# A change to a kernel

A Trainium2 kernel in raw Bass. Each change is traced through the code before it is run; then its result is given, and at the end why.

## The inputs

The reference program's inputs, by name, type and shape:

~~~text
x: float32 [64, 32, 256]
ctx_1024: float32 [64, 257, 256]
mask_BxS2_bk0: bool [64, 257]
L0_xattn_rms_scale: float32 [256]
L0_xattn_q_w: float32 [4, 256, 64]
L0_xattn_kv_w: float32 [2, 1, 256, 64]
L0_xattn_out_w: float32 [4, 64, 256]
L0_attn_Wq: float32 [256, 256]
L0_attn_Wk: float32 [256, 256]
L0_attn_Wv: float32 [256, 256]
L0_attn_Wo: float32 [256, 256]
L0_attn_qn_w: float32 [16]
L0_attn_kn_w: float32 [16]
L0_ffn_Wg: float32 [256, 8]
L0_ffn_W1: float32 [8, 256, 512]
L0_ffn_W2: float32 [8, 512, 256]
L1_xattn_Wq_c: float32 [256, 256]
L1_xattn_bq_c: float32 [256]
L1_xattn_Wk_s: float32 [256, 256]
L1_xattn_bk_s: float32 [256]
L1_xattn_Wv_s: float32 [256, 256]
L1_xattn_bv_s: float32 [256]
L1_xattn_Wq_s: float32 [256, 256]
L1_xattn_bq_s: float32 [256]
L1_xattn_Wk_c: float32 [256, 256]
L1_xattn_bk_c: float32 [256]
L1_xattn_Wv_c: float32 [256, 256]
L1_xattn_bv_c: float32 [256]
L1_xattn_Wg: float32 [256, 512]
L1_xattn_bg: float32 [256]
L1_attn_Q_w: float32 [16, 256, 64]
L1_attn_Q_b: float32 [16, 64]
L1_attn_K_w: float32 [16, 256, 64]
L1_attn_K_b: float32 [16, 64]
L1_attn_V_w: float32 [16, 256, 64]
L1_attn_V_b: float32 [16, 64]
L1_attn_O_w: float32 [16, 64, 256]
L1_attn_O_b: float32 [256]
L1_ffn_Wr: float32 [256, 8]
L1_ffn_br: float32 [8]
L1_ffn_W_up: float32 [4, 256, 682]
L1_ffn_b_up: float32 [4, 682]
L1_ffn_W_down: float32 [8, 682, 256]
L1_ffn_b_down: float32 [8, 256]
L2_xattn_tab_g: float32 [256]
L2_xattn_tab_b: float32 [256]
L2_xattn_vid_g: float32 [256]
L2_xattn_vid_b: float32 [256]
L2_xattn_Wq: float32 [256, 768]
L2_xattn_Wk: float32 [256, 768]
L2_xattn_Wv: float32 [256, 768]
L2_xattn_q_g: float32 [768]
L2_xattn_q_b: float32 [768]
L2_xattn_k_g: float32 [768]
L2_xattn_k_b: float32 [768]
L2_xattn_Wo: float32 [768, 256]
L2_xattn_bo: float32 [256]
L2_attn_norm_g: float32 [256]
L2_attn_norm_b: float32 [256]
L2_attn_Wq: float32 [256, 1024]
L2_attn_Wkv: float32 [256, 2048]
L2_attn_q_scale: float32 [64]
L2_attn_k_scale: float32 [64]
L2_attn_null_kv: float32 [16, 4, 64]
L2_attn_Wout: float32 [1024, 256]
L2_ffn_w1_w: float32 [1024, 256]
L2_ffn_w1_s: float32 [1024]
L2_ffn_w2_w: float32 [1024, 256]
L2_ffn_w2_s: float32 [1024]
L2_ffn_h1_w: float32 [1024, 1024]
L2_ffn_h1_s: float32 [1024]
L2_ffn_h2_w: float32 [1024, 1024]
L2_ffn_h2_s: float32 [1024]
L2_ffn_w3_w: float32 [256, 1024]
L2_ffn_w3_s: float32 [256]
L3_xattn_Wq: float32 [256, 256]
L3_xattn_bq: float32 [256]
L3_xattn_Wk: float32 [256, 256]
L3_xattn_bk: float32 [256]
L3_xattn_Wv: float32 [256, 256]
L3_xattn_bv: float32 [256]
L3_xattn_Wo: float32 [256, 256]
L3_xattn_bo: float32 [256]
L3_attn_Wq: float32 [1024, 256]
L3_attn_Wk: float32 [1024, 256]
L3_attn_Wv: float32 [1024, 256]
L3_attn_Wo: float32 [256, 1024]
L3_attn_bo: float32 [256]
L3_ffn_packed_weight: int32 [16384]
L3_ffn_weight_scale: float32 [1]
L3_ffn_bias: float32 [256]
~~~

## The kernel

This version passes the check below. Parts that the changes do not touch are left out, as marked.

~~~python
from contextlib import ExitStack
import numpy as np
import concourse.bass as bass
from concourse import mybir
ALU = mybir.AluOpType
ACT = mybir.ActivationFunctionType
AX = mybir.AxisListType
F32 = mybir.dt.float32
F32R = mybir.dt.float32r
I32 = mybir.dt.int32
U8 = mybir.dt.uint8
BF16 = mybir.dt.bfloat16
# ... lines 13 to 27 left out
class Sig:
    def __init__(self, sem, unit):
        self.sem, self.unit, self.n, self.base = sem, unit, 0, 0
    def up(self):
        self.n += self.unit
        return self.sem, self.unit
    def at(self, k):
        return self.sem, self.base + k * self.unit
    def back(self, k):
        return self.sem, self.n - k * self.unit
    def now(self):
        return self.sem, self.n
class Waits:
    def __init__(self, e):
        self.e, self.past = e, {}
    def wait_ge(self, value):
        sem, n = value
        if n > self.past.get(sem.num, 0):
            self.past[sem.num] = n
            self.e.wait_ge(sem, n)
class Banks:
    def __init__(self, banks):
        self.banks, self.order, self.place = banks, [], {}
    def take(self, key):
        n = len(self.order)
        self.order.append(key)
        self.place[key] = self.banks[n % len(self.banks)]
        return self.place[key], self.order[n - len(self.banks)] if n >= len(self.banks) else None
    def of(self, key):
        return self.place[key]
def ticks(n, stages, order):
    lag = {k: k[0] if isinstance(k, tuple) else k for k in order}
    for t in range(n + max(lag.values())):
        for k in order:
            if k in stages and 0 <= t - lag[k] < n:
                stages[k](t - lag[k])
class Kern:
    def __init__(self, nc, ctx, A, out):
# ... lines 66 to 72 stand in the diff
        self.cols, self.mvc = T("cols", [128, NCOL]), T("mvc", [128, 64, 2, 2])
        self.rms1 = T("rms1", [128, 2])
        self.big = ctx.enter_context(nc.psum_tensor("psum", [128, 4096], F32))
        self.bank = [self.big[:, 512 * i:512 * (i + 1)] for i in range(8)]
        for name in ("x", "stat", "stat_parts", "dve_step", "pool_step"):
            self.sig(name, lasting=True)
        self.sig("cols", 16, lasting=True)
        self.block = ctx.enter_context(nc.Block())
# ... lines 81 to 86 stand in the diff
                self.sigs[name] = Sig(self.ctx.enter_context(self.nc.semaphore(f"{self.tag}_{name}")), unit)
                self.made += not lasting
            else:
# ... lines 90 to 98 left out
    def col(self, name, c=None):
        o, n = CAT[name]
        return self.cols[:, o:o + n] if c is None else self.cols[:, o + c:o + c + 1]
    def w(self, e):
        key = str(e.engine)
        if key not in self.waits:
# ... lines 105 to 118 left out
def load_rows(e, sig, ap, dram, split=2):
    K, M = dram.shape
    c = max(1, K // 128)
    src = dram.rearrange("(c p) m -> p c m", c=c)
    for cc in range(0, c, split):
        load(e, sig, ap[:, cc:cc + split, :], src[:, cc:cc + split, :])
def matmuls(e, out, pairs, start=True, stop=True, skip=False):
# ... lines 126 to 151 stand in the diff
                t.then_inc(*self.ps.up())
    def pool(self, e, w):
        K, step = self.K, self.K.sig("pool_step")
        a, b = 1.0, self.EPS
        if self.second is not None:
            a, b = 1.0 + self.second[0], self.EPS * self.second[0]
        for g in range(4):
            sl = slice(4 * g, 4 * g + 4)
            w.wait_ge(K.sig("stat").at(4 * g + 4 if self.first else 4 * g - 12))
# ... lines 161 to 163 left out
    def dve(self, e, w):
        K = self.K
# ... lines 166 to 168 left out
        def apply(g):
            w.wait_ge(self.rs.at(g + 1))
            for i in range(4 * g, 4 * g + 4):
                e.tensor_scalar(K.xn[:, i, :], K.x[:, i, :], K.mv[:, i, 0:1], K.rs[:, i:i + 1], ALU.subtract,
                                ALU.mult).then_inc(*self.xn.up())
# ... lines 174 to 180 stand in the diff
                e.tensor_scalar(o, z, gain[:, 0:1], 0.0 if offset is None else offset[:, 0:1], ALU.mult,
                                ALU.add).then_inc(*self.dv.up())
        ticks(4, {0: apply, 1: evict}, [0, 1])
    def act(self, e, w):
        K = self.K
# ... lines 186 to 192 stand in the diff
                e.activation(o, z, ACT.Identity, scale=gain[:, 1:2],
                             bias=0.0 if offset is None else offset[:, 1:2]).then_inc(*self.ac.up())
def statistics(K, e, w, i):
# ... lines 196 to 216 left out
def l0_xattn(K):
    A, S, L = K.A, K.sig, K.landing
    ident, ones, negh, cols, rms1, bank = K.ident, K.ones, K.negh, K.cols, K.rms1, K.bank
    x, xn, xT, mvc, mv, rs = K.x, K.xn, K.xT, K.mvc, K.mv, K.rs
    with ExitStack() as sc:
        T = lambda name, shape, dt=F32: K.tile(name, shape, dt, sc)
        wq, wkv, wo = T("wq", [128, 2, 256]), T("wkv", [128, 2, 128]), T("wo", [128, 2, 256])
# ... lines 224 to 235 left out
        P, PT = [T(f"P{k}", [128, 384]) for k in range(2)], [T(f"PT{k}", [128, 384]) for k in range(2)]
        sm, stc, rr = T("sm", [128, 64, 4]), T("stc", [128, 2, 2, 6]), T("rr", [128, 64, 2])
        oT = [T(f"oT{k}", [128, 2, 128]) for k in range(2)]
# ... lines 239 to 241 left out
        tok, full, row = [[L(f"{n}{k}") for k in range(4)] for n in ("ctx_tok", "ctx_in", "mask_row")]
# ... lines 243 to 250 left out
        p_turn, PT_ok, o_ps, o_low, o_high, o_turn, oT_ok, y_ps = (S("p_turned"), S("PT"), S("o_ps"), S("o_low"),
# ... lines 252 to 254 left out
        mark = {}
# ... lines 256 to 311 left out
        def pe(e):
# ... lines 313 to 318 left out
            def take(key):
                z, prev = banks.take(key)
                if prev:
                    freed(prev)
                return z
# ... lines 324 to 495 left out
        def dve(e):
# ... lines 497 to 563 left out
            def scale(b):
# ... lines 565 to 578 left out
        def act(e):
# ... lines 580 to 584 left out
            def evict(g):
                w.wait_ge(folded.at(1))
                for c in range(2):
                    w.wait_ge(n_turn.at(2 * g + c + 1))
                    e.activation(xT[:, c, g * 512:(g + 1) * 512], norm_bank(g, c), ACT.Copy, scale=rms1[:, c:c + 1]).then_inc(*xT_ok.up())
# ... lines 590 to 600 left out
            e.activation(vt[:], z[0:64, 64:128], ACT.Copy, scale=mvt[:, 3:4]).then_inc(*t_v.up())
            e.activation(tmp[:, 0, :], z[0:64, 0:64], ACT.Copy, scale=mvt[:, 3:4]).then_inc(*t_v.up())
# ... lines 603 to 619 left out
            def keysT(b):
# ... lines 621 to 624 left out
                copy_act(e, kT[b % 4][0:64, 0:256], bank[1][0:64, 0:256]).then_inc(*kT_ok.up())
# ... lines 626 to 631 left out
            def probsT(b):
# ... lines 633 to 635 left out
                copy_act(e, PT[b % 2][:], bank[4][:, 0:384]).then_inc(*PT_ok.up())
            def scale(b):
# ... lines 638 to 646 left out
            def outT(b):
# ... lines 648 to 651 left out
                if i >= 2:
                    w.wait_ge(y_ps.at(i - 1))
                copy_act(e, oT[i % 2][:], bank[7][:, 0:256].rearrange("p (c t) -> p c t", c=2)).then_inc(*oT_ok.up())
            ticks(64, {2: keys, 4: keysT, 6: power, 7: probsT, 8: scale, 9: outT}, [9, 2, 4, 6, 7, 8])
# ... lines 656 to 662 stand in the diff
        self.loaded = None
        self.nch, self.rows = 16 * hd // 128, 128 // hd
        self.off = 2 if nulls is not None else 0
# ... lines 666 to 672 stand in the diff
        o, c = (0, 256) if self.shared else (self.rows, 0)
        self.s_bank, self.o_bank = K.bank[0:self.rows], [b[:, c:c + self.nch * 32] for b in K.bank[o:o + 4]]
        self.rest = K.bank[4:8] if self.shared else K.bank[6:8]
        self.s_all = K.big[:, 0:512 * self.rows].rearrange("p (r c) -> p r c", r=self.rows)[:, :, 0:self.nch * self.nk] \
            .rearrange("p r (c k) -> p r c k", c=self.nch)
        self.o_all = K.big[:, 512 * o:512 * o + 2048].rearrange("p (j c) -> p j c", j=4)[:, :, c:c + self.nch * 32] \
# ... lines 679 to 681 left out
        self.o_ps, self.o_act, self.o_dve, self.y_ps, self.x_bias = S("o_ps"), S("oT"), S("oT_dve"), S("y_ps"), S("x_bias")
# ... lines 683 to 687 left out
    def pe(self, e, w, banks, ready):
        p, hd, nch, R = self.p, self.hd, self.nch, self.rows
        def scores(i):
# ... lines 691 to 693 left out
            if self.shared and i >= 5:
                w.wait_ge(self.o_act.at(i - 4))
                w.wait_ge(self.o_dve.at(i - 4))
# ... lines 697 to 703 left out
        def constant(i):
            w.wait_ge(self.loaded)
            w.wait_ge(self.PT_ok.at(i + 1))
            if i >= 1:
                w.wait_ge(self.o_act.at(i))
                w.wait_ge(self.o_dve.at(i))
# ... lines 710 to 714 left out
        def values(i):
            v, PT, null = ready(w, i)[2], self.PT[i % 2], self.nulls is not None
            w.wait_ge(self.PT_ok.at(i + 1))
            if i >= 1:
                w.wait_ge(self.o_act.at(i))
                w.wait_ge(self.o_dve.at(i))
            if self.shared:
                w.wait_ge(self.s_read.at(min(i + 5, 16)))
            for ch in range(nch):
                for j in range(4):
                    for par in range(R):
                        s, b = slice(32 * j, 32 * j + 32), ch * R + par
                        t = e.matmul(self.o_bank[j][par * hd:(par + 1) * hd, ch * 32:ch * 32 + 32], v[s, b * hd:(b + 1) * hd],
                                     PT[s, par * nch + ch, :], start=not null, stop=True, skip_group_check=null)
            t.then_inc(*self.o_ps.up())
        def project(i):
            z, prev = banks.take(("y", i))
            if prev is not None:
# ... lines 733 to 739 stand in the diff
        def bias(i):
            w.wait_ge(row[1])
            e.tensor_tensor(x[:, i, :], x[:, i, :], row[0], ALU.add).then_inc(*self.x_bias.up())
        return {self.p + 2: bias} if self.biased else {}
    def dve(self, e, w, banks):
# ... lines 745 to 765 left out
        def divide(i):
# ... lines 767 to 770 left out
            if self.eps:
                e.tensor_scalar(m1, m1, self.eps, None, ALU.add).then_inc(*step.up())
# ... lines 773 to 779 left out
            if self.nulls is not None:
                e.transpose(self.PnT[i % 2][:], s[:, :, 0:2])
            e.transpose(self.PT[i % 2][:], s[:, :, off:nk]).then_inc(*self.PT_ok.up())
        def outT(i):
# ... lines 784 to 791 stand in the diff
                w.wait_ge(self.x_bias.at(i + 1))
            add_x(self.K, e, i, banks.of(("y", i))[:, 0:256])
        return {p: top, p + 3: divide, p + 4: outT, p + 5: total}
    def act(self, e, w, banks):
        p, NS = self.p, self.NS
        def power(i):
            P = self.P[i % NS][:]
            w.wait_ge(self.sub.at(i + 1))
            if self.mask is not None:
                e.activation(P, P, ACT.Exp).then_inc(*self.exps.up())
            else:
                e.activation(P, P, ACT.Exp, scale=self.scale).then_inc(*self.exps.up())
        def outT(i):
# ... lines 805 to 811 stand in the diff
    if K.sig("x").at(0)[1]:
        w.wait_ge(K.sig("x").at(0))
def l0_attn(K):
    A, S, L, xT = K.A, K.sig, K.landing, K.xT
    with ExitStack() as sc:
        T = lambda name, shape, dt=F32: K.tile(name, shape, dt, sc)
        wqk, wv, wo = T("wqk", [128, 2, 512]), T("wv", [128, 2, 256]), T("wo", [128, 4, 256])
# ... lines 819 to 821 left out
        wt, norm = L("weights"), Norm(K)
        at = SelfAttention(K, sc, 32, 4, wo, scale=0.25)
        qk_in, v_ok, qT_ok, qk_turn, qk_ps = S("qk"), S("v"), S("qT"), S("qk_turned"), S("qk_ps")
        sq_ok, ms_ok, rs_ok, qk_ok, zero = S("qk_sq"), S("qk_ms"), S("qk_rs"), S("qk_norm"), S("qkv_zero")
        mark, pstep = {}, S("pool_step")
# ... lines 827 to 837 left out
        def pe(e):
# ... lines 839 to 843 left out
            def p1(i):
                norm.ready(w, i // 4)
                w.wait_ge(mark["w"])
                for what, wt_ in (("qk", wqk), ("v", wv)):
                    z, prev = banks.take((what, i))
                    if prev:
                        w.wait_ge(freed(prev))
                    z = z[:, 0:256] if what == "v" else z
                    matmuls(e, z, [(xT[:, c, i * 128:(i + 1) * 128], wt_[:, c, :]) for c in range(2)]).then_inc(*qk_ps.up())
            def p2(i):
                flat = qk[i % 4][:].rearrange("p (c h) d -> p c (h d)", c=8)
                w.wait_ge(qk_ok.at(i + 1))
                for m in range(2):
                    z, prev = banks.take(("T", i, m))
                    if prev:
                        w.wait_ge(freed(prev))
# ... lines 860 to 862 left out
            def ready(w, i):
                w.wait_ge(qT_ok.at(2 * i + 2))
                w.wait_ge(v_ok.at(i + 1))
                return qT[i % 3], kT[i % 3][:].rearrange("p c (j k) -> p c j k", j=4), v[i % 10][:].rearrange("p h d -> p (h d)")
            norm.all_ready(w)
            ticks(16, {0: p1, 3: p2, **at.pe(e, w, banks, ready)}, at.pe_order)
        def pool(e):
# ... lines 870 to 875 left out
            def roots(i):
                m = ms[:, i % 3, :]
                w.wait_ge(ms_ok.at(i + 1))
                e.tensor_scalar(m, m, 1.0 / 16, float(np.finfo(np.float32).eps), ALU.mult, ALU.add).then_inc(*pstep.up())
# ... lines 880 to 882 left out
        def dve(e):
            w = K.w(e)
            barrier(K, w)
            norm.dve(e, w)
            banks = mark["banks"]
            def p1(i):
                k = i % 2
                w.wait_ge(zero.at(4))
                w.wait_ge(qk_ps.at(2 * i + 1))
                if i >= 4:
                    w.wait_ge(qk_turn.at(2 * (i - 4) + 2))
                e.tensor_copy(qk[i % 4][:, :, 0:16], banks.of(("qk", i))[:].rearrange("p (h d) -> p h d", h=32)).then_inc(*qk_in.up())
                w.wait_ge(sq_ok.at(i + 1))
                e.tensor_reduce(ms[:, i % 3, :], sq[k][:].rearrange("p (h d) -> p h d", h=32), AX.X, ALU.add).then_inc(*ms_ok.up())
            def p1b(i):
                a = qk[i % 4][:, :, 0:16]
                w.wait_ge(rs_ok.at(i + 1))
                e.tensor_tensor(a, a, ms[:, i % 3, :].unsqueeze(2).to_broadcast([128, 32, 16]), ALU.mult).then_inc(*qk_ok.up())
            ticks(16, {0: p1, 2: p1b, **at.dve(e, w, banks)}, at.order)
        def act(e):
# ... lines 903 to 906 left out
            def p1(i):
                w.wait_ge(qk_in.at(i + 1))
                if i >= 2:
                    w.wait_ge(ms_ok.at(i - 1))
                e.activation(sq[i % 2][:].rearrange("p (h d) -> p h d", h=32), qk[i % 4][:, :, 0:16], ACT.Square).then_inc(*sq_ok.up())
                w.wait_ge(zero.at(14))
                w.wait_ge(qk_ps.at(2 * i + 2))
                copy_act(e, v[i % 10][:, :, 0:16],
                         banks.of(("v", i))[:, 0:256].rearrange("p (h d) -> p h d", h=16)).then_inc(*v_ok.up())
            def p2(i):
                for m, (dst, nw) in enumerate(((qT, "L0_attn_qn_w"), (kT, "L0_attn_kn_w"))):
                    w.wait_ge(qk_turn.at(2 * i + m + 1))
                    e.activation(dst[i % 3][:].rearrange("p c t -> p (c t)"), banks.of(("T", i, m))[:], ACT.Copy,
                                 scale=K.col(nw, 0)).then_inc(*qT_ok.up())
            w.wait_ge(L("cols").at(0))
            ticks(16, {0: p1, 3: p2, **at.act(e, w, banks)}, at.order)
        K.layer(sp, pe, pool, dve, act)
def wide_attn(K, pre, bias, eps, scale, keep, brow_name):
# ... lines 925 to 939 stand in the diff
        def by_act(n):
            return n % 2 == 0 if bias and n < 8 else n % 2 == 1
        def quarter(i, part):
            return range(6 * (i % 2) + 3 * part, 6 * (i % 2) + 3 * part + 3)
        def freed(key):
            if key[0] == "p":
                return (p_act if by_act(key[2]) else p_dve).at(6 * key[1] + key[2] // 2 + 1)
            return {"fold": brow_ok.at(1), "bias": bb_ok.at(1)}[key[0]] if key[0] != "y" else at.freed(key)
        def sp(e):
            w = K.w(e)
            barrier(K, w)
# ... lines 951 to 1007 stand in the diff
                u = i // 2
                for n in quarter(i, part):
# ... lines 1010 to 1013 left out
                    if n < 8:
                        dst, bn, m = (q, k)[n // 4][u % 2], ("L1_attn_Q_b", "L1_attn_K_b")[n // 4], 2 * (n % 4)
                        for mo in range(2 if bias else 1):
                            o, ps = dst[:, m + mo, :], z[:, mo * 256:(mo + 1) * 256]
                            if not bias:
                                o, ps = dst[:, m:m + 2, :].rearrange("p m t -> p (m t)"), z[:]
# ... lines 1020 to 1024 left out
                    else:
                        o = v[u % 4][:, (n - 8) // 2, (n % 2) * 512:(n % 2 + 1) * 512]
                        t = copy_act(e, o, z[:]) if mine == "act" else e.tensor_copy(o, z[:])
                    t.then_inc(*done.up())
            return {(0, "a"): lambda i: p1(i, 0), (0, "b"): lambda i: p1(i, 1)}
        def dve(e):
            w = K.w(e)
# ... lines 1032 to 1050 stand in the diff
    wide_attn(K, "L1a", True, 0.0, 0.125, True, "L1_attn_O_b")
def l3_attn(K):
    wide_attn(K, "L3a", False, 1e-10, 0.125, False, "L3_attn_bo")
def l2_attn(K):
    A, S, L, xT = K.A, K.sig, K.landing, K.xT
    with ExitStack() as sc:
        T = lambda name, shape, dt=F32: K.tile(name, shape, dt, sc)
        wq, wk, wv = [T("w" + n, [128, 2, 1024]) for n in "qkv"]
        wo = T("wo", [128, 8, 256])
        bias, nk, nv = T("alibi", [128, 16, 34]), T("nk", [32, 128]), T("nv", [128, 8, 128])
# ... lines 1061 to 1067 left out
        wt, nk_in, w_in = L("weights"), L("null_k_in"), {n: L("w" + n) for n in "qkv"}
        norm, gain, offset = Norm(K), K.col("L2_attn_norm_g"), K.col("L2_attn_norm_b")
        bc_ok, bq_ps, bq_ok, wq_ok, qs_ok = S("offsets"), S("q_bias_ps"), S("q_bias"), S("wq_gain"), S("q_scale")
        nk_sq, nk_rs, nk_ok, nk_turn, nkT_ok, kT_null = S("null_k_sq"), S("null_k_rs"), S("null_k"), S("null_k_turned"), S("null_kT"), S("kT_nulls")
        at = SelfAttention(K, sc, 64, 3, wo, scale=8.0, mask=[bias[:, 0:8, :], bias[:, 8:16, :]], nulls=nv)
# ... lines 1073 to 1075 left out
        mark, pstep = {}, S("pool_step")
# ... lines 1077 to 1098 left out
        def pe(e):
# ... lines 1100 to 1105 left out
            def take(key):
                z, prev = banks.take(key)
                if prev:
                    w.wait_ge(freed(prev))
                return z
# ... lines 1111 to 1114 left out
            w.wait_ge(w_in["q"].at(2))
# ... lines 1116 to 1118 left out
            def p1(i, a):
                if a:
                    w.wait_ge(w_in["k"].at(2))
                else:
                    w.wait_ge(wq_ok.at(2))
                for n in range(2 * a, 2 * a + 2):
                    z = take(("p", i, n))
                    matmuls(e, z[:], [(xT[:, c, i * 128:(i + 1) * 128],
                                       (wq, wk)[a][:, c, (n % 2) * 512:(n % 2 + 1) * 512])
                                      for c in range(2)]).then_inc(*p_ps.up())
# ... lines 1129 to 1142 left out
            def ready(w, i):
                w.wait_ge(T_act.at(2 * i + 2))
                w.wait_ge(T_dve.at(2 * i + 2))
                w.wait_ge(v_ok.at(2 * i + 2))
                w.wait_ge(kT_null.at(2))
                return qT[i % 2], kT[i % 2], v[i % 8]
# ... lines 1149 to 1176 left out
        def dve(e):
# ... lines 1178 to 1194 left out
            def p1(i, a):
                for n in range(2 * a, 2 * a + 2):
                    if a == 0:
                        w.wait_ge(p_ps.at(6 * i + 4 + n + 1))
                        w.wait_ge(qs_ok.at(1))
                        if i >= 2:
                            w.wait_ge(turned.at(4 * (i - 2) + 4))
                        half = slice(n * 512, (n + 1) * 512)
                        e.scalar_tensor_tensor(out=qn[i % 2][:, 0, half], in0=banks.of(("p", i, n))[:], scalar=qs[:, 1, i:i + 1],
                                               in1=bq[:, half], op0=ALU.mult, op1=ALU.add).then_inc(*p_dve.up())
                    w.wait_ge(sq_ok.at(4 * i + (n + 2) % 4 + 1))
                    e.tensor_reduce(ss[i % 2][:, n, :], sq[n % 2][:].rearrange("p (h d) -> p h d", d=64), AX.X,
                                    ALU.add).then_inc(*ss_ok.up())
# ... lines 1208 to 1216 left out
                    e.tensor_scalar(o[:, 0:4], banks.of(("T", i, n))[:].rearrange("p (c j q) -> p c j q", c=4, j=4),
                                    K.col(("L2_attn_q_scale", "L2_attn_k_scale")[n // 2], 0), None, ALU.mult).then_inc(*T_dve.up())
            ticks(16, {(0, "q"): lambda i: p1(i, 0), (0, "k"): lambda i: p1(i, 1), 1: p1b, 2: p2, **at.dve(e, w, banks)},
                  [2, 3, 1, 6, (0, "k"), 7, 8, (0, "q")])
        def act(e):
# ... lines 1222 to 1230 left out
            def p1(i, a):
# ... lines 1232 to 1248 left out
            def p2(i):
                for n in (1, 3):
                    w.wait_ge(turned.at(4 * i + n + 1))
                    o = (qT[i % 2][:].rearrange("p c (j q) -> p c j q", j=4), kT[i % 2][:, :, :, 2:34])[n // 2]
                    e.activation(o[:, 4:8], banks.of(("T", i, n))[:].rearrange("p (c j q) -> p c j q", c=4, j=4), ACT.Copy,
                                 scale=K.col(("L2_attn_q_scale", "L2_attn_k_scale")[n // 2], 0)).then_inc(*T_act.up())
# ... lines 1255 to 1257 left out
class Router:
    def __init__(self, K, sc, norm, wg, brow):
        T, S = (lambda name, shape, dt=F32: K.tile(name, shape, dt, sc)), K.sig
        self.K, self.norm, self.wg, self.brow = K, norm, wg, brow
# ... lines 1262 to 1272 left out
    def pe(self, e, w, weights, between=None):
        K, z = self.K, self.K.bank[2]
# ... lines 1275 to 1296 left out
        K, step, probs, m, cnt, thr = self.K, self.K.sig("dve_step"), self.probs, self.m, self.cnt, self.thr
# ... lines 1298 to 1363 left out
def l0_ffn(K):
    NT = 23
    K.cross = CrossWeights(K)
    A, S, L, G_, x, xn, bank = K.A, K.sig, K.landing, K.gathered, K.x, K.xn, K.bank
    with ExitStack() as sc:
        T = lambda name, shape, dt=F32: K.tile(name, shape, dt, sc)
        wg, jt, kt, pn, zero = T("wg", [128, 2, 8]), T("jt", [128, NT + 1]), T("kt", [128, 16]), T("pn", [128, 1]), T("zero", [128, 256])
        norm = Norm(K)
        router = Router(K, sc, norm, wg, None)
        un, mx, first = T("un", [128, 16]), T("mx", [128, 16]), T("first", [128, 8, 16])
        tno, iota = T("tno", [128, 16]), T("iota", [128, 256])
        key, oh, gate = T("key", [128, 8, 16]), T("oh", [128, 8, 16]), T("gate", [128, 8, 16])
        wtok, sa, sb = T("wtok", [128, 16]), T("sa", [128, 8, 16]), T("sb", [128, 8, 16])
        cnt, tiles, inc = T("ecnt", [128, 8]), T("tiles", [128, 8]), [T(f"inc{k}", [128, 8]) for k in range(2)]
        pos, posi, split, lo, at = T("pos", [128, 16]), T("posi", [128, 16], I32), T("split", [128, 2, 16], I32), T("lo", [128, 16]), T("at", [128, 16])
# ... lines 1379 to 1381 left out
        W, X = [T(f"w{k}", [128, 2048]) for k in range(6)], [T(f"x{k}", [128, 256]) for k in range(8)]
        XT, hT = [T(f"xT{k}", [128, 2, 128]) for k in range(2)], [T(f"hT{k}", [128, 4, 128]) for k in range(3)]
        Y = [T(f"y{k}", [128, 256]) for k in range(4)]
        wt, xs_in, sum_in, back_in = L("weights"), L("xs_in"), L("sum_in"), [L(f"x_back{g}") for g in range(4)]
        w_in, x_in, added = [L(f"w{k}_in") for k in range(6)], [G_(f"gathered{k}") for k in range(8)], [G_(f"added{k}") for k in range(4)]
        inf_ok, inv_ps, gidx_ok, sidx_ok = S("token_info"), S("inv_ps"), S("gather_ids"), S("scatter_ids")
        zero_ok, gate_ok, pre, rank, e_part, e_cnt, wi_ok = (S("zero"), S("gate"), S("gate_before"), S("rank"),
            S("expert_part"), S("expert_count"), S("tile_expert"))
        turned, xt_ok, h_ps, h_ok, y_ps, y_ok, step = (S("x_turned"), S("xT"), S("h_ps"), S("h"), S("y_ps"), S("y"),
                                                       S("dve_step"))
        off, mark = bass.IndirectOffsetOnAxis, {}
# ... lines 1393 to 1440 left out
            def up(j):
                z, d, a = bank[j % 2], XT[j % 2], W[j % 6]
                w.wait_ge(w_in[j % 6].at(j // 6 + 1))
                w.wait_ge(xt_ok.at(j + 1))
                if j >= 2:
                    w.wait_ge(h_ok.at(j - 1))
                for m in range(4):
                    t = matmuls(e, z[:, m * 128:(m + 1) * 128],
                                [(a[:, c * 512 + m * 128:c * 512 + (m + 1) * 128], d[:, c, :]) for c in range(2)])
                t.then_inc(*h_ps.up())
# ... lines 1451 to 1601 left out
            def up(j):
                w.wait_ge(h_ps.at(j + 1))
                if j >= 3:
                    w.wait_ge(y_ps.at(j - 2))
                e.activation(hT[j % 3][:].rearrange("p m t -> p (m t)"), bank[j % 2][:], ACT.Gelu).then_inc(*h_ok.up())
            ticks(NT, {2: up}, [2])
        K.layer(sp, pe, pool, dve, act)
class CrossWeights:
    NAMES = ("qc", "ks", "kc", "qs", "vc", "vs", "g")
    def __init__(self, K):
        self.K, self.scope = K, ExitStack()
        T = lambda name, shape: K.tile("next_" + name, shape, F32, self.scope)
        self.wts = {n: T("w" + n, [128, 4 if n == "g" else 2, 256]) for n in self.NAMES}
        self.X1, self.bcol, self.lerp, self.jm = T("X1", [128, 2, 2048]), T("bcol", [128, 10]), T("lerp", [128, 2]), T("jm", [128, 4])
        self.M = self.X1[:, 0, 0:1024].rearrange("p (n c d) -> p n c d", n=2, c=2)
        self.ok, self.small = {n: K.sig(f"cross_w{n}_in", 16, lasting=True) for n in self.NAMES}, K.sig("cross_small_in", 16, lasting=True)
# ... lines 1618 to 1623 left out
    A, S, L, x, xT, ident, ones = K.A, K.sig, K.landing, K.x, K.xT, K.ident, K.ones
    with ExitStack() as sc:
        T = lambda name, shape, dt=F32: K.tile(name, shape, dt, sc)
        sc.enter_context(K.cross.scope)
        ahead = K.cross
        wn, wts, wlo, jm, X1, M, bcol, w_in = ahead.NAMES, ahead.wts, ahead.lerp, ahead.jm, ahead.X1, ahead.M, ahead.bcol, ahead.ok
# ... lines 1630 to 1637 left out
        norm, mark, order = Norm(K), {}, [9, 8, 7, 6, 5, 4, 3, 2, 1, 0]
# ... lines 1639 to 1644 left out
        diff, part, mixed, y_ps, xs, step = S("mix_diff"), S("mix_part"), S("mix"), S("y_ps"), S("x"), S("dve_step")
# ... lines 1646 to 1687 left out
            def take(key):
                z, prev = banks.take(key)
                if prev:
                    w.wait_ge(freed(prev))
                return z
# ... lines 1693 to 2005 left out
def l1_ffn(K):
    F = 682
    K.clip = clip = ClipWeights(K)
    A, S, L, x, xn, bank, ones = K.A, K.sig, K.landing, K.x, K.xn, K.bank, K.ones
    with ExitStack() as sc:
        T = lambda name, shape, dt=F32: K.tile(name, shape, dt, sc)
# ... lines 2012 to 2015 left out
        norm, mark = Norm(K), {}
        router = Router(K, sc, norm, wg, (br[:], lambda: mark["w"]))
        info, inf2, gf = T("info", [128, 8, 16, 3], F32R), T("inf2", [128, 8, 16, 2, 3], F32R), T("gf", [128, 8, 16])
        sa, sb, rk, lo, half = T("sa", [128, 8, 16]), T("sb", [128, 8, 16]), T("rk", [128, 8, 16]), T("lo", [128, 8, 16]), T("half", [128, 2, 8, 16])
        oh = [T(f"oh{k}", [128, 16, 128], F32R) for k in range(2)]
        gid, idi = T("gid", [128, 16, 3]), T("idi", [128, 16], I32)
        X, XT = [T(f"x{k}", [128, 256]) for k in range(4)], [T(f"xT{k}", [128, 2, 256]) for k in range(2)]
        hT, yf = [T(f"hT{k}", [128, 6, 256]) for k in range(2)], [T(f"yf{k}", [128, 256]) for k in range(4)]
        wt, xs_in, sum_in, added, back_in = L("weights"), L("xs_in"), L("sum_in"), K.gathered("scattered"), [L(f"x_back{g}") for g in range(4)]
        w1_in, w2_in, x_in = [L(f"up_in{k}") for k in range(2)], [L(f"down_in{k}") for k in range(3)], [K.gathered(f"gathered{k}") for k in range(4)]
        info_ok, pre, rank, oh_ok, id_ps, gid_ok, idi_ok = (S("info"), S("gate_before"), S("rank"), S("onehot"), S("id_ps"),
                                                            S("ids"), S("idi"))
        turned, xt_ok, h_ps, h_ok, y_ps, yf_ok, step = (S("x_turned"), S("xT"), S("h_ps"), S("h"), S("y_ps"), S("y_gated"),
                                                        S("dve_step"))
# ... lines 2030 to 2093 left out
            def up(n):
                q = n // 2
                w.wait_ge(w1_in[q % 2].at(q // 2 + 1))
                w.wait_ge(xt_ok.at(n + 1))
                for m in range(6):
                    j = 6 * n + m
                    if j >= 3:
                        w.wait_ge(h_ok.at(j - 2))
                    matmuls(e, bank[1 + j % 3][0:rows(m), 0:256],
                            [(w1[q % 2][:, c, m * 128:m * 128 + rows(m)], XT[n % 2][:, c, :])
                             for c in range(2)]).then_inc(*h_ps.up())
# ... lines 2105 to 2206 left out
            def up(n):
                w.wait_ge(ones_ok.at(2))
                if n >= 2:
                    w.wait_ge(y_ps.at(n - 1))
                for m in range(6):
                    j, M = 6 * n + m, rows(m)
                    w.wait_ge(h_ps.at(j + 1))
                    e.activation(hT[n % 2][0:M, m, :], bank[1 + j % 3][0:M, 0:256], ACT.Silu,
                                 bias=K.col("L1_ffn_b_up", 6 * (n // 2) + m)[0:M]).then_inc(*h_ok.up())
# ... lines 2216 to 2219 left out
        self.K, self.scope, self.early = K, ExitStack(), ExitStack()
        T = lambda name, shape, scope=self.scope: K.tile("next_" + name, shape, F32, scope)
        S = lambda name, unit=1: K.sig("clip_" + name, unit, lasting=True)
        self.wq, self.wk, self.wv, self.wo = T("wq", [128, 2, 768]), T("wk", [128, 2, 768]), T("wv", [128, 2, 768]), T("wo", [128, 6, 256])
        self.kb, self.bo, self.brow, self.bb = T("kb", [128, 6, 12]), T("bo", [1, 256]), T("brow", [1, 256]), T("bb", [128, 256])
# ... lines 2225 to 2230 left out
        self.banks = Banks(K.bank[3:8])
# ... lines 2232 to 2236 left out
        self.c0_ps, self.c0_ok, self.bo_ps, self.brow_ok, self.bb_ps, self.bb_ok = (S("c0_ps"), S("c0"), S("bo_ps"), S("brow"),
            S("bias_ps"), S("bias"))
        self.pstep, self.astep = S("pool_step"), S("act_step")
    def ready(self, w):
        for v in (self.wv_ok, self.wkT_ok, self.G_ok, self.bb_ok):
            w.wait_ge(v.at(0))
    def sp(self, e):
        K, A = self.K, self.K.A
# ... lines 2245 to 2256 left out
        K, w, pstep = self.K, self.K.w(e), self.pstep
# ... lines 2258 to 2272 left out
        K, w, banks = self.K, self.K.w(e), self.banks
        D, wk, wv, wgT = self.D, self.wk, self.wv, self.wgT
        def take(*key):
            z, prev = banks.take(key)
            if prev:
                self.freed(w, prev)
            return z
# ... lines 2280 to 2310 left out
        K, w = self.K, self.K.w(e)
        w.wait_ge(self.brow_ok.at(1))
        z, prev = self.banks.take(("bias", 0))
        self.freed(w, prev)
        e.matmul(z[:, 0:256], K.ones[0:1, :], self.brow[:], start=True, stop=True).then_inc(*self.bb_ps.up())
        for key in self.banks.order:
# ... lines 2317 to 2326 left out
        K, w = self.K, self.K.w(e)
        wk, wv, ws, wkT, wgT, GG, bsq, astep, prep = self.wk, self.wv, self.ws, self.wkT, self.wgT, self.GG, self.bsq, self.astep, self.banks
# ... lines 2329 to 2363 left out
def l2_xattn(K):
    A, S, L, x, xT, ident, ones, negh, mvc, bank = K.A, K.sig, K.landing, K.x, K.xT, K.ident, K.ones, K.negh, K.mvc, K.bank
    with ExitStack() as sc:
# ... lines 2367 to 2381 left out
        PT = [flat[:, 2313 + 768 * k:2313 + 768 * (k + 1)].rearrange("p (t n) -> p t n", t=2) for k in range(2)]
# ... lines 2383 to 2444 left out
            def take(*key):
                z, prev = banks.take(key)
                if prev:
                    freed(w, prev)
                return z
# ... lines 2450 to 2927 left out
            def take(*key):
                z, prev = banks.take(key)
                if prev:
                    w.wait_ge(freed(prev))
                return z
            def three(z, pairs, h0):
                for c in range(8):
                    w.wait_ge(h_ok.at(h0 + c + 1))
                    for u, (p, q) in enumerate(((0, 0), (1, 0), (0, 1))):
                        a, b = pairs(p, q, c)
                        t = e.matmul(z, a, b, start=c == 0 and u == 0, stop=c == 7 and u == 2)
                return t
# ... lines 2940 to 2977 left out
            def parts(h, m, u):
                e.tensor_copy(h[0][:, m, :], u[:]).then_inc(*h_hi.up())
                w.wait_ge(h_hi.now())
                e.tensor_tensor(h[1][:, m, :], u[:], h[0][:, m, :], ALU.subtract).then_inc(*h_ok.up())
# ... lines 2982 to 3093 left out
            def take(*key):
                z, prev = banks.take(key)
                if prev:
                    freed(w, prev)
                return z
# ... lines 3099 to 3316 left out
            def take(*key):
                z, prev = banks.take(key)
                if prev:
                    w.wait_ge(xqT_ok.at(2 * prev[1] + prev[2] + 1) if prev[0] == "T" else xs.at(4 * prev[1] + prev[2] + 1))
                return z
# ... lines 3322 to 3541 left out
def kernel(**inputs):
# ... lines 3543 to 3551 left out
    A["xs"] = nc.dram_tensor("xs", (2048, 256), F32, kind="Internal").ap()
# ... lines 3553 to 3556 left out
~~~

## The check

Each version is built for the chip and then run in the instruction-level simulator with its race detector on. The run must end, and the outputs must be finite and agree with the reference within bounds. A version can fail by a data race, a semaphore race, a deadlock, NaN or inf, wrong values, a read of memory that it has not written, or a refusal by the build. The simulator fills memory that was never written with NaN and refuses most reads of bytes that still belong to an earlier tile. The race detector takes semaphore waits and drains, with what follows from them, as order. Queue order serves between TensorE's matmuls and transposes, except in the row-tile case below; on another engine it does not order a compute instruction's write after an earlier compute instruction's read, whatever the distance. It also counts as data races, when nothing orders them, two engines on one PSUM bank and 32-partition quadrant, reads included; two matmuls from different row tiles of one tiling mode into one bank and quadrant; and two Pool instructions in which different Q7 cores both read or both write the same 16 partitions, the cores being counted from each operand's start partition. A wait on an engine's compute instruction covers its earlier compute instructions. Most reads of SBUF or PSUM bytes last written under another tensor's name are refused, padding included.

## Change 1, to the kernel above

~~~diff
--- before.py
+++ after.py
@@ -66,7 +66,9 @@
         self.nc, self.ctx, self.A, self.out = nc, ctx, A, out
         self.sigs, self.lasting, self.idle, self.made, self.tag = {}, set(), [], 0, "g"
         T = self.tile
-        self.x, self.xn, self.xT = T("x", [128, 16, 256]), T("xn", [128, 16, 256]), T("xT", [128, 2, 2048])
+        self.x = T("x", [128, 16, 256])
+        self.xn, self.xn_parts = self.shared("xn", [128, 16, 256])
+        self.xT, self.xT_parts = self.shared("xT", [128, 2, 2048])
         self.ident, self.ones, self.lower = T("ident", [128, 128]), T("ones", [128, 128]), T("lower", [128, 128])
         self.negh = T("negh", [128, 64])
         self.mv, self.rs, self.st = T("mv", [128, 16, 2]), T("rs", [128, 16]), T("st", [128, 16, 6])
@@ -81,6 +83,10 @@
         self.waits = {}
     def tile(self, name, shape, dt=F32, scope=None):
         return (scope or self.ctx).enter_context(self.nc.sbuf_tensor(f"{self.tag}_{name}", shape, dt))
+    def shared(self, name, shape, scope=None):
+        with ExitStack() as first:
+            parts = self.tile(name + "_parts", shape, F32R, first)
+        return self.tile(name, shape, F32, scope), parts
     def sig(self, name, unit=1, lasting=False):
         if name not in self.sigs:
             if lasting or self.made < 88:
@@ -126,26 +132,33 @@
     for n, (lhsT, rhs) in enumerate(pairs):
         ins = e.matmul(out, lhsT, rhs, start=start and n == 0, stop=stop and n == len(pairs) - 1, skip_group_check=skip)
     return ins
+def three(e, out, pairs, start=True, stop=True):
+    return matmuls(e, out, [(a[p], b[q]) for a, b in pairs for p, q in ((0, 0), (1, 0), (0, 1))], start, stop)
 def copy_act(e, out, in_):
     return e.activation(out, in_, ACT.Copy)
 class Norm:
     EPS = 1e-5
-    def __init__(self, K, second=None, first=False):
+    def __init__(self, K, second=None, first=False, lo=None, banks=(0, 2, 4, 6)):
         S = K.sig
+        self.lo, self.at_bank, self.hi_ok = lo, banks, S("ln_xT_hi")
         self.K, self.second, self.first = K, second, first
         self.rs, self.xn, self.ps, self.dv, self.ac = S("ln_rs"), S("ln_xn"), S("ln_turned"), S("ln_xT_dve"), S("ln_xT_act")
         self.banks = {}
     def all_ready(self, w):
-        w.wait_ge(self.dv.at(4))
-        w.wait_ge(self.ac.at(4))
+        self.ready(w, 3)
     def ready(self, w, g):
         w.wait_ge(self.dv.at(g + 1))
         w.wait_ge(self.ac.at(g + 1))
+    def hi_at(self, g, c):
+        return self.K.xT_parts[:, c, g * 512:(g + 1) * 512]
+    def parts(self, c, a, b):
+        g, o = a // 512, a // 512 * 512
+        return self.hi_at(g, c)[:, a - o:b - o], self.lo(g, c)[:, a - o:b - o]
     def pe(self, e, w):
         K = self.K
         for g in range(4):
             for c in range(2):
-                z = self.banks[g, c] = K.bank[2 * g + c]
+                z = self.banks[g, c] = K.bank[self.at_bank[g] + c]
                 for i in range(4 * g, 4 * g + 4):
                     w.wait_ge(self.xn.at(i + 1))
                     t = e.transpose(z[:, (i % 4) * 128:(i % 4 + 1) * 128], K.xn[:, i, c * 128:(c + 1) * 128], K.ident[:])
@@ -174,7 +187,14 @@
         def evict(g):
             w.wait_ge(self.ps.at(2 * g + 1))
             o, z = K.xT[:, 0, g * 512:(g + 1) * 512], self.banks[g, 0]
-            if self.second is None:
+            if self.lo is not None:
+                e.tensor_copy(self.hi_at(g, 0), z).then_inc(*self.hi_ok.up())
+                w.wait_ge(self.hi_ok.now())
+                w.wait_ge(self.ps.at(2 * g + 2))
+                e.tensor_tensor(self.lo(g, 0), z, self.hi_at(g, 0), ALU.subtract)
+                w.wait_ge(self.ac.at(g + 1))
+                e.tensor_tensor(self.lo(g, 1), self.banks[g, 1], self.hi_at(g, 1), ALU.subtract).then_inc(*self.dv.up())
+            elif self.second is None:
                 e.tensor_copy(o, z).then_inc(*self.dv.up())
             else:
                 _, gain, offset = self.second
@@ -186,7 +206,9 @@
         for g in range(4):
             w.wait_ge(self.ps.at(2 * g + 2))
             o, z = K.xT[:, 1, g * 512:(g + 1) * 512], self.banks[g, 1]
-            if self.second is None:
+            if self.lo is not None:
+                copy_act(e, self.hi_at(g, 1), z).then_inc(*self.ac.up())
+            elif self.second is None:
                 copy_act(e, o, z).then_inc(*self.ac.up())
             else:
                 _, gain, offset = self.second
@@ -656,7 +678,7 @@
         K.layer(sp, pe, pool, dve, act)
 class SelfAttention:
     NS = 4
-    def __init__(self, K, sc, hd, p, wo, scale=1.0, mask=None, mask_op=ALU.add, nulls=None, eps=0.0, biased=False):
+    def __init__(self, K, sc, hd, p, wo, scale=1.0, mask=None, mask_op=ALU.add, nulls=None, eps=0.0, biased=False, parts=False):
         self.K, self.hd, self.p, self.wo, self.scale = K, hd, p, wo, scale
         self.mask, self.mask_op, self.nulls, self.eps, self.biased = mask, mask_op, nulls, eps, biased
         T, S = (lambda name, shape: K.tile(name, shape, F32, sc)), K.sig
@@ -666,7 +688,12 @@
         self.nk = 32 + self.off
         self.P, self.PT = [T(f"P{k}", [128, 16, self.nk]) for k in range(self.NS)], [T(f"PT{k}", [128, 16, 32]) for k in range(2)]
         self.nm = T("nm", [128, self.NS, 3, 16])
-        self.oT = [T(f"oT{k}", [128, self.nch, 128]) for k in range(2)]
+        if parts:
+            lo = K.tile("oTlo", [128, self.nch, 128], F32R, sc)
+            self.oT = [[K.tile(f"oThi{k}", [128, self.nch, 128], F32R, sc), lo] for k in range(2)]
+        else:
+            self.oT = [[T(f"oT{k}", [128, self.nch, 128])] for k in range(2)]
+        self.parts, self.wo_ok, self.o_hi = parts, None, S("oT_hi")
         if nulls is not None:
             self.PnT = [T(f"PnT{k}", [128, 32]) for k in range(2)]
         self.shared = self.rows == 4
@@ -733,7 +760,12 @@
                 w.wait_ge(self.bank_freed(prev))
             w.wait_ge(self.o_act.at(i + 1))
             w.wait_ge(self.o_dve.at(i + 1))
-            matmuls(e, z[:, 0:256], [(self.oT[i % 2][:, ch, :], self.wo[:, ch, :]) for ch in range(nch)]).then_inc(*self.y_ps.up())
+            o = self.oT[i % 2]
+            if self.parts:
+                w.wait_ge(self.wo_ok)
+                three(e, z[:, 0:256], [([a[:, ch, :] for a in o], [a[:, ch, :] for a in self.wo]) for ch in range(nch)]).then_inc(*self.y_ps.up())
+            else:
+                matmuls(e, z[:, 0:256], [(o[0][:, ch, :], self.wo[:, ch, :]) for ch in range(nch)]).then_inc(*self.y_ps.up())
         return {p: scores, (p + 4, "constant"): constant, p + 4: values, p + 5: project}
     def pool(self, e, w, row=None):
         x = self.K.x
@@ -784,8 +816,17 @@
             w.wait_ge(self.o_ps.at(i + 1))
             if i >= 2:
                 w.wait_ge(self.y_ps.at(i - 1))
-            o = self.oT[i % 2][:].rearrange("p c (j q) -> p c j q", j=4)
-            e.tensor_copy(o[:, :, 2:4, :], self.o_all[:, :, 2:4, :]).then_inc(*self.o_dve.up())
+            o = [a[:].rearrange("p c (j q) -> p c j q", j=4) for a in self.oT[i % 2]]
+            if not self.parts:
+                e.tensor_copy(o[0][:, :, 2:4, :], self.o_all[:, :, 2:4, :]).then_inc(*self.o_dve.up())
+                return
+            e.tensor_copy(o[0][:, :, 2:4, :], self.o_all[:, :, 2:4, :]).then_inc(*self.o_hi.up())
+            w.wait_ge(self.o_hi.now())
+            if i >= 1:
+                w.wait_ge(self.y_ps.at(i))
+            e.tensor_tensor(o[1][:, :, 2:4, :], self.o_all[:, :, 2:4, :], o[0][:, :, 2:4, :], ALU.subtract)
+            w.wait_ge(self.o_act.at(i + 1))
+            e.tensor_tensor(o[1][:, :, 0:2, :], self.o_all[:, :, 0:2, :], o[0][:, :, 0:2, :], ALU.subtract).then_inc(*self.o_dve.up())
         def total(i):
             w.wait_ge(self.y_ps.at(i + 1))
             if self.biased:
@@ -805,7 +846,7 @@
             w.wait_ge(self.o_ps.at(i + 1))
             if i >= 2:
                 w.wait_ge(self.y_ps.at(i - 1))
-            o = self.oT[i % 2][:].rearrange("p c (j q) -> p c j q", j=4)
+            o = self.oT[i % 2][0][:].rearrange("p c (j q) -> p c j q", j=4)
             copy_act(e, o[:, :, 0:2, :], self.o_all[:, :, 0:2, :]).then_inc(*self.o_act.up())
         return {p + 2: power, p + 4: outT}
 def barrier(K, w):
@@ -925,15 +966,19 @@
     A, S, L, xT, ones = K.A, K.sig, K.landing, K.xT, K.ones
     with ExitStack() as sc:
         T = lambda name, shape, dt=F32: K.tile(name, shape, dt, sc)
-        wq, wk, wv = [T("w" + n, [128, 2, 1024]) for n in "qkv"]
-        wo, bo, brow = T("wo", [128, 8, 256]), T("bo", [1, 256]), T("brow", [1, 256])
+        raw = {n: K.shared("w" + n, [128, 2, 1024], sc) for n in "qkvo"}
+        W = {n: (T(f"w{n}hi", [128, 2, 1024], F32R), raw[n][1]) for n in "qkvo"}
+        raw = {n: raw[n][0] for n in "qkvo"}
+        wo, bo = raw["o"][:].rearrange("p a (b d) -> p (a b) d", b=4), T("bo", [1, 256])
         ng, bb = T("ng", [128, 32]) if keep else None, T("bb", [128, 256])
         q, k = [T(f"q{n}", [128, 8, 256]) for n in range(2)], [T(f"k{n}", [128, 8, 256]) for n in range(2)]
         v = [T(f"v{n}", [128, 2, 1024]) for n in range(4)]
-        wt, norm = L("weights"), Norm(K)
+        wt = L("weights")
+        norm = Norm(K, lo=lambda g, c: K.xn_parts[:, 4 * g + 2 * c:4 * g + 2 * c + 2, :].rearrange("p i d -> p (i d)"), banks=(6, 4, 2, 0))
         mask = [ng[:].unsqueeze(1).to_broadcast([128, 8, 32])] * 2 if keep else None
-        w_in = {n: L("w" + n) for n in "qkv"}
-        at = SelfAttention(K, sc, 64, 2, wo, scale=scale, mask=mask, mask_op=ALU.min, eps=eps, biased=True)
+        w_in, w_hi, w_lo = {n: L("w" + n) for n in "qkvo"}, S("w_hi"), S("w_lo")
+        wop = [a[:].rearrange("p a (b d) -> p (a b) d", b=4) for a in W["o"]]
+        at = SelfAttention(K, sc, 64, 2, wop, scale=scale, mask=mask, mask_op=ALU.min, eps=eps, biased=True, parts=True)
         p_ps, p_act, p_dve, fold_ps, brow_ok, bb_ps, bb_ok = (S("qkv_ps"), S("qkv_act"), S("qkv_dve"), S("brow_ps"), S("brow"),
             S("bias_ps"), S("bias"))
         mark = {}
@@ -951,57 +996,67 @@
             load(e, wt, bo[:], A[brow_name].rearrange("(a n) -> a n", a=1))
             if keep:
                 load(e, wt, ng[:], A["causal"])
-            load_rows(e, wt, wo, A[pre + "_o"], split=4)
             mark["w"] = wt.now()
-            for n, a in (("q", wq), ("k", wk), ("v", wv)):
-                load_rows(e, w_in[n], a, A[pre + "_" + n], split=1)
+            for n in "qkv":
+                load_rows(e, w_in[n], raw[n], A[pre + "_" + n], split=1)
+            load_rows(e, w_in["o"], wo, A[pre + "_o"], split=4)
         def pe(e):
             w = K.w(e)
             barrier(K, w)
             norm.pe(e, w)
             at.bank_freed, banks = freed, Banks(at.rest)
             mark["banks"] = banks
-            norm.all_ready(w)
-            w.wait_ge(mark["w"])
-            if bias:
-                z, _ = banks.take(("fold", 0))
-                matmuls(e, z[0:1, 0:256], [(K.col("L1_attn_V_b", ch), wo[:, ch, :]) for ch in range(8)]).then_inc(*fold_ps.up())
-                w.wait_ge(brow_ok.at(1))
-            z, _ = banks.take(("bias", 0))
-            e.matmul(z[:, 0:256], ones[0:1, :], (brow if bias else bo)[:], start=True, stop=True).then_inc(*bb_ps.up())
-            def take(u, n):
-                z, prev = banks.take(("p", u, n))
+            def take(*key):
+                z, prev = banks.take(key)
                 if prev:
                     w.wait_ge(freed(prev))
                 return z
+            def row(i):
+                if i:
+                    return
+                w.wait_ge(mark["w"])
+                if bias:
+                    w.wait_ge(w_in["o"].at(2))
+                    matmuls(e, take("fold", 0)[0:1, 0:256], [(K.col("L1_attn_V_b", ch), wo[:, ch, :]) for ch in range(8)]).then_inc(*fold_ps.up())
+                    z = take("bias", 0)
+                    w.wait_ge(brow_ok.at(1))
+                else:
+                    z = take("bias", 0)
+                e.matmul(z[:, 0:256], ones[0:1, :], bo[:], start=True, stop=True).then_inc(*bb_ps.up())
             def p1(i, part):
                 u = i // 2
+                norm.ready(w, u // 2)
                 for n in quarter(i, part):
-                    w.wait_ge(w_in["qkv"[n // 4]].at(2))
-                    z = take(u, n)
+                    w.wait_ge(w_lo.at(n // 4 + 1))
+                    z, (hi, lo) = take("p", u, n), W["qkv"[n // 4]]
                     if n < 8:
                         for mo in range(2):
-                            m = 2 * (n % 4) + mo
-                            t = matmuls(e, z[:, mo * 256:(mo + 1) * 256],
-                                        [((wq, wk)[n // 4][:, c, m * 128:(m + 1) * 128], xT[:, c, u * 256:(u + 1) * 256])
-                                         for c in range(2)])
+                            m = slice((2 * (n % 4) + mo) * 128, (2 * (n % 4) + mo + 1) * 128)
+                            t = three(e, z[:, mo * 256:(mo + 1) * 256],
+                                      [((hi[:, c, m], lo[:, c, m]), norm.parts(c, u * 256, (u + 1) * 256)) for c in range(2)])
                     else:
-                        tok, hf = u * 256 + (n - 8) // 2 * 128, n % 2
-                        t = matmuls(e, z[:], [(xT[:, c, tok:tok + 128], wv[:, c, hf * 512:(hf + 1) * 512]) for c in range(2)])
+                        tok, hf = u * 256 + (n - 8) // 2 * 128, slice(n % 2 * 512, (n % 2 + 1) * 512)
+                        t = three(e, z[:], [(norm.parts(c, tok, tok + 128), (hi[:, c, hf], lo[:, c, hf])) for c in range(2)])
                     t.then_inc(*p_ps.up())
             def ready(w, i):
                 u, n = i // 2, i % 2
+                norm.all_ready(w)
                 w.wait_ge(p_act.at(6 * u + 6))
                 w.wait_ge(p_dve.at(6 * u + 6))
                 return (q[u % 2][:, :, n * 128:(n + 1) * 128],
                         k[u % 2][:, :, n * 128:(n + 1) * 128].rearrange("p c (j k) -> p c j k", j=4), v[u % 4][:, n, :])
-            ticks(16, {(0, "a"): lambda i: p1(i, 0), (0, "b"): lambda i: p1(i, 1), **at.pe(e, w, banks, ready)},
-                  [2, (0, "a"), 6, 7, (0, "b")])
+            ticks(16, {(0, "a"): lambda i: p1(i, 0), (0, "b"): lambda i: p1(i, 1), (1, "row"): row, **at.pe(e, w, banks, ready)},
+                  [2, (0, "a"), 6, 7, (0, "b"), (1, "row")])
         def pool(e):
             w = K.w(e)
             norm.pool(e, w)
             barrier(K, w)
             ticks(16, at.pool(e, w, (bb[:], bb_ok.at(1))), at.order)
+        def split(e, w, n):
+            hi, lo = W["qkvo"[n]]
+            w.wait_ge(w_hi.at(n + 1))
+            e.tensor_tensor(lo[:], raw["qkvo"[n]][:], hi[:], ALU.subtract).then_inc(*w_lo.up())
+        at.wo_ok = w_lo.at(4)
         def evict(e, w, banks, mine):
             done = p_act if mine == "act" else p_dve
             def p1(i, part):
@@ -1032,19 +1087,28 @@
             barrier(K, w)
             norm.dve(e, w)
             banks = mark["banks"]
-            w.wait_ge(mark["w"])
-            if bias:
-                w.wait_ge(fold_ps.at(1))
-                e.tensor_tensor(brow[:], banks.of(("fold", 0))[0:1, 0:256], bo[:], ALU.add).then_inc(*brow_ok.up())
-            w.wait_ge(bb_ps.at(1))
-            e.tensor_copy(bb[:], banks.of(("bias", 0))[:, 0:256]).then_inc(*bb_ok.up())
-            ticks(16, {**evict(e, w, banks, "dve"), **at.dve(e, w, banks)}, [2, (0, "a"), 5, 6, 7, (0, "b")])
+            for n in range(3):
+                split(e, w, n)
+            def row(i):
+                if i:
+                    return
+                w.wait_ge(mark["w"])
+                if bias:
+                    w.wait_ge(fold_ps.at(1))
+                    e.tensor_tensor(bo[:], banks.of(("fold", 0))[0:1, 0:256], bo[:], ALU.add).then_inc(*brow_ok.up())
+                w.wait_ge(bb_ps.at(1))
+                e.tensor_copy(bb[:], banks.of(("bias", 0))[:, 0:256]).then_inc(*bb_ok.up())
+                split(e, w, 3)
+            ticks(16, {**evict(e, w, banks, "dve"), (1, "row"): row, **at.dve(e, w, banks)}, [2, (0, "a"), 5, 6, 7, (0, "b"), (1, "row")])
         def act(e):
             w = K.w(e)
             barrier(K, w)
             norm.act(e, w)
             banks = mark["banks"]
             w.wait_ge(L("cols").at(0))
+            for n in range(4):
+                w.wait_ge(w_in["qkvo"[n]].at(2))
+                copy_act(e, W["qkvo"[n]][0][:], raw["qkvo"[n]][:]).then_inc(*w_hi.up())
             ticks(16, {**evict(e, w, banks, "act"), **at.act(e, w, banks)}, [4, (0, "a"), 6, (0, "b")])
         K.layer(sp, pe, pool, dve, act)
 def l1_attn(K):
~~~

### Trace

**Step 1, the hunks in order.**
- `Kern.__init__`: `xn` and `xT` come from `shared`, which also gives F32R `xn_parts` and `xT_parts`.
- `shared`: allocates an F32R tile, releases it, then allocates the F32 tile.
- Module `three`: the products hi·hi, lo·hi, hi·lo in one accumulation group.
- `Norm`: new `lo`, `banks`, semaphore `ln_xT_hi`, helpers `hi_at` and `parts`. `evict` and `act` get a split path.
- `SelfAttention`: `parts` gives two `oThi`, one `oTlo`, `o_hi`, `wo_ok`. `project` and both `outT` change.
- `wide_attn`: raw, hi and lo weights, `w_hi`, `w_lo`, `brow` folded into `bo`, norm banks (6,4,2,0), a `row` stage at lag 1, `split`, ACT weight copies.

**Step 2, aliases.** `with ExitStack() as first: parts = self.tile(...)` releases the tile before `return self.tile(name, shape, F32, scope), parts`. Size and shape match and nothing is allocated in between, so both names should cover the same bytes. The allocator itself is not printed. The weight reads are whole: DMA writes `raw`, ACT writes `hi`, `split` writes all of `lo`. PE reads only `hi` and `lo`, apart from the fold, which reads raw `wo`.

**Step 3, space in bytes per partition.** Kern: 3·16384 for `x`, `xn`, `xT`; 1536 for `ident`, `ones`, `lower`; `negh` 256; `mv`, `rs`, `st` 128+64+384; `mvc` 1024; `rms1` 8. That is 52552, plus 4·NCOL. Layer: raw 32768, hi 32768, `bo` 1024, `ng` 128, `bb` 1024, `q` 16384, `k` 16384, `v` 32768, together 133248. Attention: `P` 8192, `PT` 4096, `nm` 768, `oT` parts 12288, together 25344. The total is 211144 + 4·NCOL. The Trainium skill's SBUF page gives about 208 KiB usable, which leaves about 1,700 bytes, room for some 420 columns. NCOL is in left-out lines; the visible column users are 8 each for the Q, K and V biases and 6 per step for `L1_ffn_b_up`. The space is narrow, but no printed line exceeds it.

**Step 4, Norm evictions.** Does `lo` overwrite `xn` before the transposes have read it? For g=0, `lo(0,0)` is rows 0-1 and `lo(0,1)` rows 2-3; both channels' transposes read rows 0-3. `w.wait_ge(self.ps.at(2 * g + 2))` stands before the first subtract: 2 at g=0, 8 at g=3. `apply(g+1)` writes other rows. DVE's own `hi` is waited for by `self.hi_ok.now()`. ACT's `hi` in channel 1 is covered by `self.ac.at(g + 1)`, which also keeps DVE off bank (g,1) while ACT reads it. The uncounted first subtract precedes the one that raises `dv`. Each subtract has one PSUM input only, which is legal.

**Step 5, banks after the norm.** Groups 0 to 3 use banks 6-7, 4-5, 2-3, 0-1. `at.rest` is banks 6-7 since `rows` is 2. PE `p1` at u=0 waits `norm.ready(w, 0)`, so banks 6-7 are evicted. At u=2 tokens 512..767 are group 1, and u//2 = 1. At u=7, g=3 and the offset is 1792-1536=256, with end 512. Do scores enter banks 0-1 too soon? `ready` now begins with `norm.all_ready(w)`; the opening of `scores` is left out, but it needs `ready` for its operands. `values` follows through `PT_ok` and calls `ready` itself.

**Step 6, weights.** ACT waits `w_in[n].at(2)`, two loads per weight (q: c=2, split 1; o: c=8, split 4). `split` waits `w_hi.at(n + 1)`, so DMA and the ACT read are finished before `lo` replaces raw bytes, element for element in one instruction. The fold matmul reads raw `wo`; can split 3 destroy it? DVE waits `fold_ps.at(1)` before `split(e, w, 3)`. With no bias there is no such reader. `project` waits `at.wo_ok`, assigned before the bodies are handed to `K.layer`, and `o_dve.at(i + 1)`, which DVE raises after `split(e, w, 3)`.

**Step 7, the row stage.** PE takes p(0,0..5) at tick 0, p(0,6..11) at tick 1, then fold (bank 6, prev p(0,10), `p_dve` 6) and bias (bank 7, prev p(0,11), `p_act` 6). At tick 2 p(1,0) waits `brow_ok` and p(1,1) waits `bb_ok`. DVE's row comes after its tick-1 evictions and needs only `mark["w"]`, fold, bias and `w_hi` 4, all produced without waiting on tick 2. `bo` is written in place and PE reads it after `brow_ok`. For L3 `bo` goes straight to the bias matmul after `mark["w"]`. No cycle appears.

**Step 8, `outT` with the single `oTlo`.** At i=0 there is no reader. At i=1 DVE waits `y_ps.at(1)`, at i=15 `y_ps.at(15)`, so project(i-1) has read `oTlo`. Can that wait hang? Project(i-1) runs on PE in tick i+6, after scores(i+4), `(0,a)` and values(i). Values(i) needs `PT_ok` from divide(i), tick i+5, and the o counts of outT(i-1). Project takes a bank last used by p n=1 or n=4 of the same tick's `(0,a)`, and DVE evicts `(0,a)` before its key 6; ACT needs nothing from DVE outT(i) there. The wait is met.

**Step 9, reads of the o banks.** DVE copies banks 4-5 while ACT copies 2-3. DVE touches 2-3 only after `o_act.at(i + 1)`, and `o_dve` rises with the last subtract, so values(i+1) cannot overwrite early. ACT rewrites `oThi[i%2]` at i+2 after `y_ps.at(i+1)`; project(i) had waited `o_dve.at(i+1)`, so DVE's reads of hi are included.

**Step 10, layer borders and legality.** The next writer of `xn` and `xT` starts behind `barrier` on `x`; the last `total` waits `y_ps` 16, after every PE read of the parts. Matmul operands are F32R on both sides, with N of 256 or 512 inside one bank. The subtracts on `o_all` have three free dimensions. Dropping the lo·lo term costs little accuracy. Semaphore recycling past 88 is left out.

**Step 11, weighing.** No race or cycle was found. The riskiest new access is `lo` written over `xn`, closed by `w.wait_ge(self.ps.at(2 * g + 2))`. The remaining risk is space, with about 1,700 bytes for the columns and any padding. A pass is forecast.

Verdict before the run: it passes the check (chance of passing: 77 in 100).

### Result

The version passed the check. It also gave the right result on a Trainium2 chip.

## Why change 1 passed

A near version failed with a data race:

~~~text
RaceCondition: Single-core race (core 0)
WRITE(g_xn_parts) without proper synchronization with prior op READ(g_xn) which is PE instruction #4739, but this WRITE is only synchronized with PE instructions through #4738.
Prior Instruction I-12666 :  PE Matmult out=[dt.float32@psum_set+3584:[[4096, 128], [1, 128]]] in=[dt.float32@g_ident_set:[[128, 128], [1, 128]], dt.float32@g_xn_set+128:[[4096, 128], [1, 128]]] start_tensor_calc=True stop_tensor_calc=True is_transpose=True tile_size=(128, 128) tile_position=(0, 0) 
[cut]
~~~

From that version to this one:

~~~diff
--- before.py
+++ after.py
@@ -191,4 +191,5 @@
                 e.tensor_copy(self.hi_at(g, 0), z).then_inc(*self.hi_ok.up())
                 w.wait_ge(self.hi_ok.now())
+                w.wait_ge(self.ps.at(2 * g + 2))
                 e.tensor_tensor(self.lo(g, 0), z, self.hi_at(g, 0), ALU.subtract)
                 w.wait_ge(self.ac.at(g + 1))
~~~

The tightest place is the first subtract in `evict`: it writes `self.lo(g, 0)`, which is `xn_parts` rows 4g and 4g+1, the bytes of `xn`. The channel-1 transposes of group g read columns 128 to 255 of those rows. `norm.pe` issues all channel-0 transposes of a group before channel 1, so `self.ps.at(2 * g + 1)` covers channel 0 only. The line `w.wait_ge(self.ps.at(2 * g + 2))` covers both.

The near version lacks just that line. Its message names the pair: a write of `g_xn_parts` against PE instruction #4739, a transpose reading `g_xn_set+128` into `psum_set+3584`. Column 3584 is 512 · 7, bank 7, so this is g=0, c=1, row i=0. Order reached only #4738, the last channel-0 transpose. The wait on `hi_ok` adds nothing, since it is DVE's own copy. The wait on `ac`, which implies both channels are turned, comes after the first subtract.

The deciding rule comes from the check's statement and the message: a write needs a semaphore path from an earlier read by another engine. The Trainium skill's overview also calls unsynced access by independent engines to the same memory a real hazard. The chip result given is for the passing version; the near version on a chip is not run.

The trace in hindsight. The forecast was right. Step 4 decided it: it asks whether `lo` overwrites `xn` before the transposes have read it, and closes on the line the near version lacks.

Step 8 is false in "p n=1 or n=4 of the same tick's `(0,a)`": `quarter(i, 0)` gives 0 to 2 or 6 to 8, and `(0,a)` runs only up to tick 15, so up to there the bank two takes back belongs to n=1 or n=7. With the bias (L1) DVE evicts both in `(0,a)`, before its key 6. Without it (L3) `by_act` gives both to ACT, which evicts them in its own `(0,a)`, with no need of DVE's outT(i), so the conclusion holds.

Step 10 is false in "Matmul operands are F32R on both sides": the fold and bias matmuls take F32 `wo`, `bo` and `ones`, and the attention matmuls take the F32 tiles `q`, `k`, `v` and `PT`. Those of `values` also have an N of 32, not 256 or 512.

Step 3 is false where it lists the visible column users: `L0_attn_qn_w`, `L0_attn_kn_w`, `L2_attn_norm_g`, `L2_attn_norm_b`, `L2_attn_q_scale` and `L2_attn_k_scale` are printed too.

Steps 2, 3, 5 and 10 rested on left-out lines or a guess: the allocator, NCOL, the opening of `scores`, and accuracy. The pass settles aliasing, space and accuracy in the check.

To carry over. When a split result is stored over a buffer that another engine is still reading, list every reader of those bytes, all channels included, and check that the wait before the first write covers the last of them, not just the producer of that instruction's input.
